# Sigmoid attention followed by a top-4 gated mixture-of-experts layer

A Trainium2 kernel in raw Bass, and a series of changes to it. Each change is traced through the code, then its result is given.

The kernel first walks over B batches, computing normalised sigmoid attention, router logits and top-4 choices, and stores token rows in `t_rows`, starting outputs in `out` and per-expert entries in `list_rows`. It then walks over blocks of 128 listed tokens, expert by expert, through `over_experts`. Pool gathers each block's rows into `xg`, or block 1's into `xg_second`, and adds weighted results into `out`; the scalar and vector engines split rows and weights into high and low float32r parts; the tensor engine transposes and multiplies. SP loads raw weights and biases; the split weights and the biases alternate between an even and an odd place per expert. Every engine runs its own program, and semaphores such as `gathered`, `xs_hi_ready`, `hi_ready` and `b_mm` order writers against readers.

## The inputs

The reference program's inputs, by name, type and shape:

~~~text
x: float32 [8, 256, 512]
ctx_2048: float32 [8, 256, 512]
g_xattn: float32 [1]
g_ffn: float32 [1]
L0_ffn_norm_w: float32 [512]
L0_ffn_gate_w: float32 [16, 512]
L0_ffn_gate_b: float32 [16]
L0_ffn_w1: float32 [16, 1024, 512]
L0_ffn_b1: float32 [16, 1024]
L0_ffn_w2: float32 [16, 512, 512]
L0_ffn_b2: float32 [16, 512]
~~~

## The kernel

This version passes the check below. Parts that the changes do not touch are left out, as marked.

~~~python
from contextlib import ExitStack
import concourse.bass as bass
from concourse import mybir
ALU = mybir.AluOpType
ACT = mybir.ActivationFunctionType
AX = mybir.AxisListType
F32 = mybir.dt.float32
F32R = mybir.dt.float32r
I32 = mybir.dt.int32
U32 = mybir.dt.uint32
P = 128
TOPK = 4
LIMIT = 7.0
ALPHA = 1.702
EPS = 1e-5
DMA = 16
PIECE = 512
def gated_attention_moe(nc, x, ctx_k, ctx_v, gates_in, norm_w, gate_wt, gate_b, w_cat, b_cat, out):
    T, H = x.shape
    B = ctx_v.shape[0]
    S = T // B
    E = gate_b.shape[0]
    I = H
    J = S // P
    KT = H // P
    WCOLS = w_cat.shape[2]
    W1COLS = KT * 2 * I
    NP1 = W1COLS // PIECE
    NPW = WCOLS // PIECE
    SHARE = NPW // 3
    PER_LOAD = 2
    LOADS = NPW // PER_LOAD
    BPE = T // P
    CAP = E * BPE
    MAXB = T * TOPK // P + E
    MAXG = MAXB + 5
    PAIRS = J * TOPK
    t_rows = nc.dram_tensor("t_rows", [T + P, H], F32, kind="Internal").ap()
    list_rows = nc.dram_tensor("list_rows", [P * CAP, 2], F32, kind="Internal").ap()
    with ExitStack() as ctx:
        def sb(name, shape, dt=F32, stack=ctx):
            return stack.enter_context(nc.sbuf_tensor(name, shape, dt))
        def sem(name):
            return ctx.enter_context(nc.semaphore(name))
# ... lines 45 to 57 left out
        iota_i = sb("iota_i", [P, MAXG], I32)
        iota_g = sb("iota_g", [P, MAXG])
        tok_i = sb("tok_i", [P, PAIRS], I32)
        pad_i = sb("pad_i", [P, 1], I32)
        zeros = sb("zeros", [P, H])
        lists = sb("lists", [P, CAP + 3, 2])
        last_block = sb("last_block", [P, E], I32)
        block_col = sb("block_col", [P, MAXG], I32)
        raw = sb("raw", [P, WCOLS])
        w_hi = [sb("w_hi_even", [P, WCOLS], F32R), None]
        w_lo = [sb("w_lo_even", [P, WCOLS], F32R), None]
        bias = sb("bias", [P, 2, 3 * H])
        first_list = sb("first_list", [P, 2, 2])
        first_i = sb("first_i", [P, 1], I32)
        gather_idx = sb("gather_idx", [P, 1], U32)
        add_idx = sb("add_idx", [P, 1], U32)
        add_gate = sb("add_gate", [P, 1])
        first_idx = sb("first_idx", [P, 2], U32)
        xg = sb("xg", [P, H])
        xg_second = sb("xg_second", [P, H])
        xs_hi = sb("xs_hi", [P, H], F32R)
        xs_lo = sb("xs_lo", [P, H], F32R)
        xt_hi = sb("xt_hi", [P, KT, P], F32R)
        xt_lo = sb("xt_lo", [P, KT, P], F32R)
        up_a = sb("up_a", [P, I])
        up_m = sb("up_m", [P, I])
        up_b = sb("up_b", [P, I])
        up_s = sb("up_s", [P, I])
        up_u = sb("up_u", [P, I])
        hid = sb("hid", [P, I])
        hid_hi = sb("hid_hi", [P, I], F32R)
        hid_lo = sb("hid_lo", [P, I], F32R)
        ht_hi = sb("ht_hi", [P, KT, P], F32R)
        ht_lo = sb("ht_lo", [P, KT, P], F32R)
        y_sb = sb("y_sb", [P, H])
        y_out = sb("y_out", [P, H])
        a = ExitStack()
# ... lines 95 to 114 left out
        top = sb("top", [P, J, 8], F32, a)
        top_i = sb("top_i", [P, J, 8], U32, a)
        top_f = sb("top_f", [P, J, TOPK], F32, a)
        diff = sb("diff", [P, J, TOPK], F32, a)
# ... lines 119 to 144 left out
        ps = [ctx.enter_context(nc.psum_tensor(f"bank{i}", [P, 512], F32)) for i in range(8)]
# ... lines 146 to 158 left out
        pads_out = sem("pads_out")
        spare_out = sem("spare_out")
        spare_ready = sem("spare_ready")
        x_in, k_in, v_in = sem("x_in"), sem("k_in"), sem("v_in")
        vec = sem("vec")
        pool_own = sem("pool_own")
        norm_ready, z_ready = sem("norm_ready"), sem("z_ready")
        radicand_ready, root_ready, q_ready = sem("radicand_ready"), sem("root_ready"), sem("q_ready")
# ... lines 167 to 170 left out
        base_ready, t_ready = sem("base_ready"), sem("t_ready")
        base_out, t_out = sem("base_out"), sem("t_out")
        tt_mm, tt_ready = sem("tt_mm"), sem("tt_ready")
        logit_mm, diff_ready, sig_ready = sem("logit_mm"), sem("diff_ready"), sem("sig_ready")
# ... lines 175 to 177 left out
        list_out, list_in = sem("list_out"), sem("list_in")
        first_in, first_ready = sem("first_in"), sem("first_ready")
        count_mm, table_ready = sem("count_mm"), sem("table_ready")
        pool_gate = sem("pool_gate")
        raw_in = [sem(f"raw_in{k}") for k in range(LOADS)]
        bias_in = sem("bias_in")
        hi_ready, lo_ready = sem("hi_ready"), sem("lo_ready")
        gathered = sem("gathered")
        xs_hi_ready, xs_lo_ready = sem("xs_hi_ready"), sem("xs_lo_ready")
        xt_mm, xt_ready = sem("xt_mm"), sem("xt_ready")
        a_mm, b_mm, a_read, b_read = sem("a_mm"), sem("b_mm"), sem("a_read"), sem("b_read")
        m_ready, sg_ready, hid_ready = sem("m_ready"), sem("sg_ready"), sem("hid_ready")
        hid_hi_ready, hid_lo_ready = sem("hid_hi_ready"), sem("hid_lo_ready")
        ht_mm, ht_ready = sem("ht_mm"), sem("ht_ready")
        y_mm, y_ready, yo_ready = sem("y_mm"), sem("y_ready"), sem("yo_ready")
        add_args, added = sem("add_args"), sem("added")
        x_v = x.rearrange("(b j p) h -> b p j h", j=J, p=P)
        k_v = ctx_k.rearrange("(b j p) h -> b p j h", j=J, p=P)
        v_v = ctx_v.rearrange("b (n p) s -> b p n s", p=P)
        out_v = out[0:T, :].rearrange("(b j p) h -> b p j h", j=J, p=P)
        t_v = t_rows[0:T, :].rearrange("(b j p) h -> b p j h", j=J, p=P)
        def wait_past(eng, s, value):
            if not isinstance(value, int) or value > 0:
                eng.wait_ge(s, value)
        def entries_of(b):
            own = isinstance(b, int) and b == B - 1
            return places[own], entries[own]
        def rows_of(g):
            return xg_second if isinstance(g, int) and g == 1 else xg
        def at(view, b):
            return view[bass.ds(b, 1)].squeeze(0) if not isinstance(b, int) else view[b]
        def over_experts(eng, block, alone=None):
            def more(e, parity, nth, start, end):
                with eng.If(start < end):
                    if alone is None or nth == 3:
                        with eng.Fori(start, end) as before:
                            block(e, parity, before + 1, before, 3)
                    else:
                        block(e, parity, start + 1, start, nth)
                        more(e, parity, nth + 1, start + 1, end)
                if alone is not None and nth < 3:
                    with eng.If(end <= start):
                        alone(e, parity, nth)
            def expert(e, parity):
                before = eng.value_load(last_block[0:1, bass.ds(e - 1, 1)], min_val=0, max_val=MAXB)
                end = eng.value_load(last_block[0:1, bass.ds(e, 1)], min_val=0, max_val=MAXB)
                block(e, parity, before + 1, before, 0)
                more(e, parity, 1, before + 1, end)
            block(0, 0, 0, None, 0)
            eng.wait_ge(table_ready, 1)
            end = eng.value_load(last_block[0:1, 0:1], min_val=0, max_val=MAXB)
            more(0, 0, 1, 0, end)
            with eng.Fori(1, E - 1, 2) as e:
                expert(e, 1)
                expert(e + 1, 0)
            expert(E - 1, (E - 1) % 2)
            return eng.value_load(last_block[0:1, E - 1:E], min_val=0, max_val=MAXB)
        block_ = ctx.enter_context(nc.Block())
        @block_.sync
        def _(sp):
            def load_raw(e, parts):
                for k in parts:
                    c = slice(k * PER_LOAD * PIECE, (k + 1) * PER_LOAD * PIECE)
                    sp.dma_start(raw[:, c], w_cat[bass.ds(e, 1), :, c].squeeze(0)).then_inc(raw_in[k], DMA)
            def load_bias(e, parity):
                sp.dma_start(bias[:, parity, :], b_cat[bass.ds(e, 1), :].squeeze(0).partition_broadcast(P)
                             ).then_inc(bias_in, DMA)
            sp.dma_start(x_sb[:, 0], at(x_v, 0)).then_inc(x_in, DMA)
# ... lines 246 to 252 left out
            def load_x(b):
                sp.wait_ge(x_in, DMA * b)
                sp.dma_start(x_sb[:, bass.ds(b % 4, 1)].squeeze(1), at(x_v, b)).then_inc(x_in, DMA)
            def load_k(b):
                sp.wait_ge(s_mm[KT - 1], b)
                sp.dma_start(k_sb[:], at(k_v, b)).then_inc(k_in, DMA)
            def load_v(b):
                sp.wait_ge(o_mm[J - 1], b)
                sp.dma_start(v_sb[:], at(v_v, b)).then_inc(v_in, DMA)
            def stores(b):
                sp.wait_ge(t_ready, J * (b + 1))
                sp.dma_start(at(t_v, b), t_sb[:]).then_inc(t_out, DMA)
                sp.wait_ge(base_ready, b + 1)
                sp.dma_start(at(out_v, b), base[:]).then_inc(base_out, DMA)
# ... lines 267 to 271 left out
            sp.wait_ge(dve_const, 1)
            sp.dma_start(t_rows[T:T + P, :], zeros[:]).then_inc(spare_out, DMA)
            sp.dma_start(out[T:T + P, :], zeros[:]).then_inc(spare_out, DMA)
            load_k(1)
            load_v(1)
            with sp.Fori(1, B - 3) as b:
                load_k(b + 1)
                stores(b - 1)
# ... lines 280 to 287 left out
            sp.wait_ge(list_out, DMA * PAIRS * (B - 2))
            sp.dma_start(first_list[:], list_rows.rearrange("(p c) w -> p c w", p=P)[:, 0:2, :]
                         ).then_inc(first_in, DMA)
            stores(B - 2)
            stores(B - 1)
            sp.wait_ge(list_out, DMA * PAIRS * B)
            sp.dma_start(lists[:, 0:CAP, :], list_rows.rearrange("(p c) w -> p c w", p=P)).then_inc(list_in, DMA)
            sp.wait_ge(table_ready, 1)
            load_bias(1, 1)
            for k in range(LOADS):
                sp.wait_ge(gathered, (2 if k < 2 else 3) * DMA)
                sp.wait_ge(hi_ready, (k + 1) * PER_LOAD)
                sp.wait_ge(lo_ready, (k + 1) * PER_LOAD)
                load_raw(1, [k])
            def expert_loads(e, parity, last_prev):
                sp.wait_ge(y_ready, last_prev + 2)
                load_bias(e + 1, 1 - parity)
            def raw_loads(e):
                for k in range(LOADS):
                    sp.wait_ge(hi_ready, NPW * (e + 1) + (k + 1) * PER_LOAD)
                    sp.wait_ge(lo_ready, NPW * (e + 1) + (k + 1) * PER_LOAD)
                    load_raw(e + 2, [k])
            raw_loads(0)
            with sp.Fori(1, E - 3, 2) as e:
                for k, parity in ((0, 1), (1, 0)):
                    sp.sem_inc(sp_gate, 1)
                    before = sp.value_load(last_block[0:1, bass.ds(e + k - 1, 1)], min_val=0, max_val=MAXB)
                    expert_loads(e + k, parity, before)
                    raw_loads(e + k)
# ... lines 317 to 322 left out
        def _(pool):
# ... lines 324 to 330 left out
            pool.iota(iota_i[:], pattern=[[1, MAXG]], base=0, channel_multiplier=0)
            pool.iota(tok_i[:], pattern=[[P, J], [0, TOPK]], base=0, channel_multiplier=1)
            pool.iota(pad_i[:], pattern=[[0, 1]], base=T, channel_multiplier=1).then_inc(pool_const, 1)
            def scatter_entries(b):
                pool.wait_ge(entry_ready, b + 1)
                pool.sem_inc(pool_gate, 1)
                place, entry = entries_of(b)
                for j in range(J):
                    for k in range(TOPK):
                        pool.indirect_dma_start(
                            out=list_rows, out_offset=bass.IndirectOffsetOnAxis(
                                ap=place[:, j, k:k + 1].bitcast(U32), axis=0),
                            in_=entry[:, j, k, :], in_offset=None).then_inc(list_out, DMA)
            pool.wait_ge(pads_out, DMA)
            scatter_entries(0)
            with pool.Fori(1, B - 2) as b:
                scatter_entries(b)
            def column(g):
                return pool.value_load(block_col[0:1, bass.ds(g, 1)], min_val=0, max_val=CAP + 2)
            def gather_first(columns):
                pool.tensor_copy(first_idx[:], columns).then_inc(pool_own, 2)
                pool.wait_ge(pool_own, 2)
                for k, rows in enumerate((xg, xg_second)):
                    pool.indirect_dma_start(
                        out=rows[:], out_offset=None, in_=t_rows,
                        in_offset=bass.IndirectOffsetOnAxis(ap=first_idx[:, k:k + 1], axis=0)).then_inc(gathered, DMA)
            def gather(g):
                c = column(g)
                pool.wait_ge(gathered, DMA * g)
                pool.sem_inc(pool_gate, 1)
                pool.tensor_copy(gather_idx[:], lists[:, bass.ds(c, 1), 0]).then_inc(pool_own, 1)
                read = 1 if isinstance(g, int) and g == 2 else g
                pool.wait_ge(xs_hi_ready, read)
                pool.wait_ge(xs_lo_ready, read)
                pool.wait_ge(pool_own, g + 1)
                pool.sem_inc(pool_gate, 1)
                pool.indirect_dma_start(
                    out=xg[:], out_offset=None, in_=t_rows,
                    in_offset=bass.IndirectOffsetOnAxis(ap=gather_idx[:], axis=0)).then_inc(gathered, DMA)
            def add_rows(g):
                c = column(g)
                pool.wait_ge(added, DMA * (g + 1))
                pool.sem_inc(pool_gate, 1)
                pool.tensor_copy(add_idx[:], lists[:, bass.ds(c, 1), 0])
                pool.tensor_copy(add_gate[:], lists[:, bass.ds(c, 1), 1]).then_inc(add_args, 1)
                pool.wait_ge(add_args, g + 1)
                pool.wait_ge(yo_ready, g + 2)
                pool.sem_inc(pool_gate, 1)
                pool.indirect_dma_start(
                    out=out, out_offset=bass.IndirectOffsetOnAxis(ap=add_idx[:], axis=0),
                    in_=y_out[:], in_offset=None, compute_op=ALU.add).then_inc(added, DMA)
            pool.wait_ge(first_in, DMA)
            pool.wait_ge(first_ready, 1)
            pool.wait_ge(t_out, DMA * (B - 1))
            pool.wait_ge(spare_out, 2 * DMA)
            tokens = pool.value_load(first_i[0:1, 0:1], min_val=0, max_val=T)
            with pool.If(tokens >= 2 * P):
                gather_first(first_list[:, :, 0])
            scatter_entries(B - 2)
            scatter_entries(B - 1)
            pool.wait_ge(base_out, DMA * B)
            pool.tensor_copy(add_idx[:], pad_i[:]).then_inc(spare_ready, 1)
            pool.wait_ge(spare_ready, 1)
            pool.indirect_dma_start(
                out=out, out_offset=bass.IndirectOffsetOnAxis(ap=add_idx[:], axis=0),
                in_=zeros[:], in_offset=None, compute_op=ALU.add).then_inc(added, DMA)
            pool.wait_ge(list_in, DMA)
            pool.wait_ge(table_ready, 1)
            pool.wait_ge(t_out, DMA * B)
            with pool.If(tokens < 2 * P):
                gather_first(lists[:, 0:2, 0])
            gather(2)
            def block(e, parity, g, before, nth):
                if before is not None:
                    add_rows(before)
                gather(g + 3)
            last = over_experts(pool, block)
            add_rows(last)
            pool.wait_ge(added, DMA * (last + 2))
            pool.wait_ge(gathered, DMA * (last + 4))
        @block_.scalar
        def _(act):
            def split_hi(e, parity, k):
                c = slice(k * PIECE, (k + 1) * PIECE)
                act.wait_ge(raw_in[k // PER_LOAD], DMA * (e + 1))
                act.activation(w_hi[parity][:, c], raw[:, c], ACT.Copy).then_inc(hi_ready, 1)
            def roots(r):
                act.wait_ge(radicand_ready, r + 1)
                act.activation(root[:], radicand[:], ACT.Sqrt).then_inc(root_ready, 1)
            def x_of(b, j):
                if isinstance(b, int):
                    return x_sb[:, b % 4, j, :]
                return x_sb[:, bass.ds(b % 4, 1), j, :].squeeze(1)
            def q_rows(b):
                act.wait_ge(norm_ready, b + 1)
                wait_past(act, s_mm[KT - 1], b)
                for j in range(J):
                    ins = act.activation(q[:, j, :], x_of(b, j), ACT.Identity, scale=inverse[:, 0, j:j + 1],
                                         bias=shift[:, 0, j:j + 1])
                ins.then_inc(q_ready, 1)
            def z_rows(b):
                act.wait_ge(norm_ready, b + 3)
                wait_past(act, t_ready, J * b)
                for j in range(J):
                    act.activation(z[:, j, :], x1[:, j, :], ACT.Identity, scale=inverse[:, 1, j:j + 1],
                                   bias=shift[:, 1, j:j + 1]).then_inc(z_ready, 1)
            def base_rows(b):
                wait_past(act, base_out, DMA * b)
                for j in range(J):
                    ins = act.activation(base[:, j, :], x1[:, j, :], ACT.Identity, scale=base_scale[:, j:j + 1],
                                         bias=base_shift[:, j:j + 1])
                ins.then_inc(base_ready, 1)
            def sigmoids(b, ns):
                for n in ns:
                    act.wait_ge(s_mm[n], b + 1)
                    if n == 0:
                        wait_past(act, o_mm[J - 1], b)
                    act.activation(score[:, n, :], ps_s[n % 3][:], ACT.Sigmoid, scale=float(S) ** -0.5
                                   ).then_inc(s_sig[n], 1)
            def turned_out(b):
                wait_past(act, logit_mm, b)
                for j in range(J):
                    act.wait_ge(tt_mm, J * b + j + 1)
                    act.activation(t_t[:, j].rearrange("p k t -> p (k t)"), ps_t[j][:], ACT.Copy
                                   ).then_inc(tt_ready, 1)
            def gate_sigmoid(b):
                act.wait_ge(diff_ready, b + 1)
                act.activation(sig[:], diff[:], ACT.Sigmoid).then_inc(sig_ready, 1)
# ... lines 459 to 465 left out
            act.wait_ge(ident_ready, 1)
            act.activation(ident_r[:], ident[:], ACT.Copy).then_inc(ident_r_ready, 1)
            act.wait_ge(pool_const, 3)
            act.activation(upper_r[:], upper[:], ACT.Copy)
            act.wait_ge(dve_const, 1)
            act.activation(ones_r[:], ones[:], ACT.Copy).then_inc(count_const, 1)
            def round_(b, q_row=True, pieces=()):
                sigmoids(b, [0])
                roots(b + 1)
                z_rows(b - 1)
                sigmoids(b, range(1, KT))
                turned_out(b - 1)
                if q_row:
                    q_rows(b + 1)
                base_rows(b - 1)
                for k in pieces:
                    split_hi(0, 0, k)
                gate_sigmoid(b - 1)
            round_(1)
            with act.Fori(2, B - 2) as b:
                round_(b)
            round_(B - 2, pieces=range(NPW // 2))
            round_(B - 1, False, pieces=range(NPW // 2, NPW))
            roots(B + 1)
            z_rows(B - 1)
            turned_out(B - 1)
            base_rows(B - 1)
            gate_sigmoid(B - 1)
            def rows_hi(g):
                act.wait_ge(gathered, DMA * (max(g, 1) + 1 if isinstance(g, int) else g + 1))
                wait_past(act, xt_mm, g)
                act.activation(xs_hi[:], rows_of(g)[:], ACT.Copy).then_inc(xs_hi_ready, 1)
            def rows_turned(g):
                act.wait_ge(xt_mm, g + 1)
                wait_past(act, b_mm, g)
                act.activation(xt_hi[:].rearrange("p k t -> p (k t)"), ps_x_hi, ACT.Copy)
                act.activation(xt_lo[:].rearrange("p k t -> p (k t)"), ps_x_lo, ACT.Copy).then_inc(xt_ready, 1)
            act.sem_inc(ht_ready, 1)
            act.sem_inc(yo_ready, 1)
            rows_hi(0)
            rows_turned(0)
            rows_hi(1)
            def hidden_turned(g):
                act.wait_ge(ht_mm, g + 1)
                act.activation(ht_hi[:].rearrange("p k t -> p (k t)"), ps_h_hi, ACT.Copy)
                act.activation(ht_lo[:].rearrange("p k t -> p (k t)"), ps_h_lo, ACT.Copy).then_inc(ht_ready, 1)
            def scale_rows(g):
                act.wait_ge(y_ready, g + 2)
                act.wait_ge(add_args, g + 1)
                act.wait_ge(added, DMA * (g + 1))
                act.activation(y_out[:], y_sb[:], ACT.Copy, scale=add_gate[:, 0:1]).then_inc(yo_ready, 1)
            def split_some(e, parity, nth, first, end):
                if nth < 3 and not (isinstance(e, int) and e == E - 1):
                    for k in range(nth * SHARE + first, nth * SHARE + end):
                        split_hi(e + 1, 1 - parity, k)
            def block(e, parity, g, before, nth):
                if nth == 0 and before is not None:
                    act.wait_ge(b_mm, before + 1)
                early, late = (0, 0) if before is None else (2, SHARE)
                split_some(e, parity, nth, 0, early)
                if before is not None:
                    hidden_turned(before)
                act.wait_ge(m_ready, g + 1)
                act.activation(up_s[:], up_m[:], ACT.Sigmoid, scale=ALPHA).then_inc(sg_ready, 1)
                split_some(e, parity, nth, early, late)
                rows_turned(g + 1)
                act.wait_ge(hid_ready, g + 1)
                act.activation(hid_hi[:], hid[:], ACT.Copy).then_inc(hid_hi_ready, 1)
                rows_hi(g + 2)
                if before is not None:
                    scale_rows(before)
                split_some(e, parity, nth, late, SHARE)
            def alone(e, parity, nth):
                split_some(e, parity, nth, 0, SHARE)
            last = over_experts(act, block, alone)
            hidden_turned(last)
            scale_rows(last)
        @block_.vector
        def _(dve):
            class Own:
                def __init__(self):
                    self.base, self.k = 0, 0
                def next_round(self, base):
                    self.base, self.k = base, 0
            own = Own()
            def link(ins, gate=False):
                own.k += 1
                ins.then_inc(vec, 1)
                dve.wait_ge(vec, own.base + own.k)
                if gate:
                    dve.sem_inc(dve_gate, 1)
# ... lines 557 to 564 left out
            dve.tensor_copy(pads[:, :, 0], pad_i[:].broadcast_to([P, CAP])).then_inc(pads_ready, 1)
            dve.memset(lists[:, CAP:CAP + 3, :], 0.0)
            link(dve.tensor_copy(col_g[:, 0:1], pad_i[:]))
            link(dve.tensor_copy(lists[:, CAP:CAP + 3, 0], col_g[:, 0:1].broadcast_to([P, 3])))
            def x_of(b, j):
                if isinstance(b, int):
                    return x_sb[:, b % 4, j, :]
                return x_sb[:, bass.ds(b % 4, 1), j, :].squeeze(1)
            def norm_stats(which, src):
                for j in range(J):
                    ins = dve.bn_stats(stats[:, which, j, :], src(j))
                link(ins, gate=True)
                for j in range(J):
                    ins = dve.bn_aggr(mv[:, which, j, :], stats[:, which, j, :])
                link(ins)
            def q_stats(b):
                dve.wait_ge(x_in, DMA * (b + 1))
                norm_stats(0, lambda j: x_of(b, j))
            def radicands():
                dve.tensor_scalar(radicand[:, 0, :], mv[:, 0, :, 1], EPS, None, ALU.add)
                link(dve.tensor_scalar(radicand[:, 1, :], mv[:, 1, :, 1], EPS, None, ALU.add))
                dve.scalar_tensor_tensor(out=radicand[:, 2, :], in0=radicand[:, 1, :], scalar=EPS,
                                         in1=mv[:, 1, :, 1], op0=ALU.mult, op1=ALU.add).then_inc(radicand_ready, 1)
            def inverses(r, only_q=False):
                dve.wait_ge(root_ready, r + 1)
                link(dve.reciprocal(inverse[:], root[:]))
                wait_past(dve, q_ready, min(r, B) if isinstance(r, int) else r)
                dve.scalar_tensor_tensor(out=shift[:], in0=mv[:, :, :, 0], scalar=-1.0, in1=inverse[:, 0:2, :],
                                         op0=ALU.mult, op1=ALU.mult).then_inc(norm_ready, 1)
                if only_q:
                    return
                wait_past(dve, base_ready, r - 2)
                dve.tensor_scalar(base_scale[:], inverse[:, 1, :], tanh_g[:, 1:2], 1.0, ALU.mult, ALU.add)
# ... lines 598 to 612 left out
            def token_rows(b):
                wait_past(dve, t_out, DMA * b)
                wait_past(dve, tt_mm, J * b)
                for j in range(J):
                    dve.wait_ge(z_ready, J * b + j + 1)
                    dve.scalar_tensor_tensor(out=t_sb[:, j, :], in0=z[:, j, :], scalar=rrms[:, j:j + 1],
                                             in1=norm_w_bc[:], op0=ALU.mult, op1=ALU.mult).then_inc(t_ready, 1)
            def choose(b):
# ... lines 621 to 624 left out
                for j in range(J):
                    ins = dve.max(top[:, j, :], logits[:, j, :])
                link(ins, gate=True)
                dve.tensor_tensor(diff[:], top[:, :, 0:TOPK], top[:, :, 0:1].broadcast_to([P, J, TOPK]),
                                  ALU.subtract).then_inc(diff_ready, 1)
                for j in range(J):
                    ins = dve.max_index(top_i[:, j, :], top[:, j, :], logits[:, j, :])
                link(ins)
                link(dve.tensor_copy(top_f[:], top_i[:, :, 0:TOPK]))
                link(dve.tensor_tensor(hot[:], iota_e[:].unsqueeze(1).unsqueeze(1).broadcast_to([P, J, TOPK, E]),
                                       top_f[:].unsqueeze(3).broadcast_to([P, J, TOPK, E]), ALU.is_equal))
                with nc.allow_low_precision(reason="zeros and ones are exact"):
                    dve.tensor_reduce(chosen[:], hot[:].rearrange("p j k e -> p j e k"), AX.X, ALU.add
                                      ).then_inc(chosen_ready, 1)
            def weigh(b):
# ... lines 640 to 645 left out
                place, entry = entries_of(b)
                if entry is entries[0]:
                    wait_past(dve, list_out, DMA * PAIRS * b)
                dve.scalar_tensor_tensor(out=entry[:, :, :, 1], in0=ex[:], scalar=tanh_g[:, 1:2],
# ... lines 650 to 652 left out
            def enter(b):
                dve.wait_ge(rank_mm, b + 1)
                link(dve.tensor_tensor(
                    hot_rank[:], hot[:], ps_r[:, J * E:2 * J * E].rearrange("p (j e) -> p j e", j=J)
                    .unsqueeze(2).broadcast_to([P, J, TOPK, E]), ALU.mult))
                link(dve.tensor_reduce(rank[:], hot_rank[:], AX.X, ALU.add))
                link(dve.tensor_copy(rank_i[:], rank[:]))
                link(dve.tensor_scalar(row_i[:], rank_i[:], P - 1, None, ALU.bitwise_and))
                dve.tensor_copy(row_f[:], row_i[:])
                link(dve.tensor_scalar(rank_i[:], rank_i[:], P.bit_length() - 1, None, ALU.logical_shift_right))
                link(dve.tensor_copy(col_f[:], rank_i[:]))
                link(dve.scalar_tensor_tensor(out=col_f[:], in0=top_f[:], scalar=float(BPE), in1=col_f[:],
                                              op0=ALU.mult, op1=ALU.add))
                link(dve.scalar_tensor_tensor(out=row_f[:], in0=row_f[:], scalar=float(CAP), in1=col_f[:],
                                              op0=ALU.mult, op1=ALU.add))
                dve.tensor_copy(entries_of(b)[0][:], row_f[:]).then_inc(entry_ready, 1)
                dve.tensor_scalar(tok_f[:], tok_f[:], float(S), None, ALU.add)
                for j in range(J):
                    ins = dve.tensor_tensor(carry[:], carry[:].bitcast(F32), chosen[:, j, :].bitcast(F32), ALU.add)
                    if j < J - 1:
                        link(ins)
                ins.then_inc(carry_ready, 1)
            def split_lo(e, parity, k):
                c = slice(k * PIECE, (k + 1) * PIECE)
                dve.wait_ge(hi_ready, NPW * e + k + 1)
                dve.tensor_tensor(w_lo[parity][:, c], raw[:, c], w_hi[parity][:, c].bitcast(F32), ALU.subtract
                                  ).then_inc(lo_ready, 1)
            link(dve.memset(mv[:], 1.0))
# ... lines 681 to 706 left out
            round_(2)
            with dve.Fori(3, B - 2) as b:
                own.next_round(dve.snap(b * links + (start - 2 * links)))
                round_(b)
                assert own.k == links, own.k
            own.next_round(start + (B - 4) * links)
            round_(B - 2, False, pieces=range(NPW // 2))
            round_(B - 1, False, pieces=range(NPW // 2, NPW))
            attended(B - 1)
            radicands()
            weigh(B - 2)
            inverses(B + 1)
            token_rows(B - 1)
            dve.wait_ge(rank_mm, B - 1)
            dve.tensor_copy(first_i[:], ps_r[:, J * E:J * E + 1]).then_inc(first_ready, 1)
            enter(B - 2)
            choose(B - 1)
            weigh(B - 1)
            enter(B - 1)
            def rows_lo(g):
                dve.wait_ge(xs_hi_ready, g + 1)
                dve.tensor_tensor(xs_lo[:], rows_of(g)[:], xs_hi[:].bitcast(F32), ALU.subtract).then_inc(xs_lo_ready, 1)
            rows_lo(0)
            dve.wait_ge(count_mm, 1)
            link(dve.tensor_scalar(n_f[:], ps_r[:, 0:E], float(P - 1), None, ALU.add))
            link(dve.tensor_copy(n_i[:], n_f[:]))
            link(dve.tensor_scalar(n_i[:], n_i[:], P.bit_length() - 1, None, ALU.logical_shift_right))
            link(dve.tensor_copy(n_f[:], n_i[:]))
            link(dve.tensor_scalar(n_f[:], n_f[:], 1.0, None, ALU.max))
            link(dve.tensor_tensor_scan(n_end[:], ones[:, 0:E], n_f[:], 0.0, ALU.mult, ALU.add))
            link(dve.tensor_scalar(skip[:], n_end[:], -1.0, None, ALU.add))
            dve.tensor_copy(last_block[:], skip[:])
            link(dve.tensor_scalar(n_f[:], n_f[:], -1.0, float(BPE), ALU.mult, ALU.add))
            link(dve.tensor_tensor(passed[:], iota_g[:].unsqueeze(2).broadcast_to([P, MAXG, E]),
                                   n_end[:].unsqueeze(1).broadcast_to([P, MAXG, E]), ALU.is_ge))
            link(dve.tensor_tensor(passed[:], passed[:], n_f[:].unsqueeze(1).broadcast_to([P, MAXG, E]), ALU.mult))
            link(dve.tensor_reduce(col_g[:], passed[:, :, 0:E - 1], AX.X, ALU.add))
            link(dve.tensor_tensor(col_g[:], col_g[:], iota_g[:], ALU.add))
            dve.tensor_copy(block_col[:], col_g[:]).then_inc(table_ready, 1)
            start_b = own.base + own.k
            links_b = 3
            dve.sem_inc(y_ready, 1)
            def out_rows(g, parity):
                dve.wait_ge(y_mm, g + 1)
                dve.wait_ge(yo_ready, g + 1)
                dve.tensor_tensor(y_sb[:], ps_y[:], bias[:, parity, 2 * I:], ALU.add).then_inc(y_ready, 1)
            def split_some(e, parity, nth, first, end):
                if nth < 3 and not (isinstance(e, int) and e == E - 1):
                    for k in range(nth * SHARE + first, nth * SHARE + end):
                        split_lo(e + 1, 1 - parity, k)
            def block(e, parity, g, before, nth):
                own.next_round(start_b if before is None else dve.snap(g * links_b + start_b))
                if before is None:
                    rows_lo(1)
                if nth == 0:
                    dve.wait_ge(bias_in, DMA * (e + 1))
                dve.wait_ge(a_mm, g + 1)
                link(dve.tensor_tensor(up_a[:], ps_a[:], bias[:, parity, 0:I], ALU.add))
                dve.tensor_scalar(up_m[:], up_a[:], LIMIT, None, ALU.min).then_inc(m_ready, 1)
                early = 0 if before is None else SHARE - 1
                split_some(e, parity, nth, 0, early)
                dve.wait_ge(b_mm, g + 1)
                link(dve.tensor_tensor(up_b[:], ps_b[:], bias[:, parity, I:2 * I], ALU.add))
                link(dve.tensor_scalar(up_b[:], up_b[:], LIMIT, -LIMIT, ALU.min, ALU.max))
                dve.scalar_tensor_tensor(out=up_u[:], in0=up_b[:], scalar=1.0, in1=up_m[:],
                                         op0=ALU.add, op1=ALU.mult).then_inc(b_read, 1)
                dve.wait_ge(sg_ready, g + 1)
                dve.wait_ge(b_read, g + 1)
                dve.tensor_tensor(hid[:], up_u[:], up_s[:], ALU.mult).then_inc(hid_ready, 1)
                if before is not None:
                    out_rows(before, 1 - parity if nth == 0 else parity)
                dve.wait_ge(hid_hi_ready, g + 1)
                dve.tensor_tensor(hid_lo[:], hid[:], hid_hi[:].bitcast(F32), ALU.subtract).then_inc(hid_lo_ready, 1)
                rows_lo(g + 2)
                split_some(e, parity, nth, early, SHARE)
            def alone(e, parity, nth):
                split_some(e, parity, nth, 0, SHARE)
            last = over_experts(dve, block, alone)
            out_rows(last, (E - 1) % 2)
        @block_.tensor
        def _(pe):
# ... lines 788 to 800 left out
            def attend(b, j):
                if j == 0:
                    pe.wait_ge(v_in, DMA * (b + 1))
                    wait_past(pe, x1_ready, b)
                for n in range(KT):
                    pe.wait_ge(s_sig[n], b + 1)
                    ins = pe.matmul(ps_o[j][:], v_sb[:, n, j * P:(j + 1) * P], score[:, n, :],
                                    start=n == 0, stop=n == KT - 1)
                ins.then_inc(o_mm[j], 1)
            def turn_t(b):
                for j in range(J):
                    pe.wait_ge(t_ready, J * b + j + 1)
                    wait_past(pe, tt_ready, J * b)
                    for k in range(KT):
                        ins = pe.transpose(ps_t[j][:, k * P:(k + 1) * P], t_sb[:, j, k * P:(k + 1) * P], ident[:])
                    ins.then_inc(tt_mm, 1)
            def router(b):
                wait_past(pe, logit_read, b)
                pe.wait_ge(carry_ready, b + 1)
                for j in range(J):
                    pe.wait_ge(tt_ready, J * b + j + 1)
                    for k in range(KT):
                        ins = pe.matmul(ps_r[:, j * E:(j + 1) * E], t_t[:, j, k, :], gate_wt_sb[:, k, :],
                                        start=k == 0, stop=k == KT - 1)
                ins.then_inc(logit_mm, 1)
# ... lines 826 to 851 left out
            round_(1, False)
            with pe.Fori(2, B) as b:
                round_(b)
            ranks(B - 2)
# ... lines 856 to 860 left out
            def turn(dst_hi, dst_lo, src_hi, src_lo):
                for dst, src in ((dst_hi, src_hi), (dst_lo, src_lo)):
                    for k in range(KT):
                        c = slice(k * P, (k + 1) * P)
                        ins = pe.transpose(dst[:, c], src[:, c], ident_r[:])
                return ins
            def turn_rows(g):
                pe.wait_ge(xs_hi_ready, g + 1)
                pe.wait_ge(xs_lo_ready, g + 1)
                wait_past(pe, xt_ready, g)
                turn(ps_x_hi, ps_x_lo, xs_hi, xs_lo).then_inc(xt_mm, 1)
            def turn_hidden(g):
                pe.wait_ge(hid_hi_ready, g + 1)
                pe.wait_ge(hid_lo_ready, g + 1)
                pe.wait_ge(ht_ready, g + 1)
                turn(ps_h_hi, ps_h_lo, hid_hi, hid_lo).then_inc(ht_mm, 1)
            def product(dst, hi, lo, wh, wl, col, step):
                n = 0
                for k in range(KT):
                    c = slice(col + k * step, col + k * step + 512)
                    for lhs, rhs in ((hi, wh), (hi, wl), (lo, wh)):
                        ins = pe.matmul(dst[:], lhs[:, k, :], rhs[:, c], start=n == 0, stop=n == 3 * KT - 1)
                        n += 1
                return ins
            def down(g, parity):
                pe.wait_ge(ht_ready, g + 2)
                pe.wait_ge(y_ready, g + 1)
                product(ps_y, ht_hi, ht_lo, w_hi[parity], w_lo[parity], W1COLS, H).then_inc(y_mm, 1)
            turn_rows(0)
            def block(e, parity, g, before, nth):
                if nth == 0:
                    pe.wait_ge(hi_ready, NPW * e + NP1)
                    pe.wait_ge(lo_ready, NPW * e + NP1)
                pe.wait_ge(xt_ready, g + 1)
                wait_past(pe, m_ready, g)
                product(ps_a, xt_hi, xt_lo, w_hi[parity], w_lo[parity], 0, 2 * I).then_inc(a_mm, 1)
                if before is not None:
                    turn_hidden(before)
                wait_past(pe, b_read, g)
                product(ps_b, xt_hi, xt_lo, w_hi[parity], w_lo[parity], I, 2 * I).then_inc(b_mm, 1)
                turn_rows(g + 1)
                if before is not None:
                    down(before, 1 - parity if nth == 0 else parity)
                if nth == 0:
                    pe.wait_ge(hi_ready, NPW * (e + 1))
                    pe.wait_ge(lo_ready, NPW * (e + 1))
# ... lines 907 to 909 left out
def kernel(**inputs):
# ... lines 911 to 918 left out
    B, S, H = x.shape
# ... lines 920 to 923 left out
    arrays = {
# ... lines 925 to 930 left out
        "in_gate_b": np.asarray(inputs["L0_ffn_gate_b"]),
        "in_w": np.concatenate([w1, w2], axis=2),
        "in_b": np.concatenate([b1, np.asarray(inputs["L0_ffn_b2"])], axis=1),
    }
    arrays = {k: np.ascontiguousarray(v) for k, v in arrays.items()}
    nc = bacc.Bacc("TRN2", target_bir_lowering=False, num_devices=1)
    args = [nc.dram_tensor(k, v.shape, mybir.dt.from_np(v.dtype), kind="ExternalInput").ap()
            for k, v in arrays.items()]
    out = nc.dram_tensor("out_rows", [B * S + 128, H], F32, kind="ExternalOutput").ap()
    gated_attention_moe(nc, *args, out)
    r = run_bass_kernel_spmd(nc, [arrays], core_ids=[0])
    return r.results[0]["out_rows"][:B * S].reshape(B, S, H)
~~~

## The check

Each version is built for the chip and then run in the instruction-level simulator with its race detector on. The run must end, and the outputs must be finite and agree with the reference within bounds. A version can fail by a data race (a PSUM bank conflict among them), a semaphore race, a deadlock, NaN or inf, wrong values, a read of memory that it has not written, or a refusal by the build. The simulator fills memory that was never written with NaN and refuses most reads of bytes that still belong to an earlier tile.

## Change 1, to the kernel above

~~~diff
--- before.py
+++ after.py
@@ -345,23 +345,19 @@
             scatter_entries(0)
             with pool.Fori(1, B - 2) as b:
                 scatter_entries(b)
+            pool.wait_ge(first_in, DMA)
+            scatter_entries(B - 2)
             def column(g):
                 return pool.value_load(block_col[0:1, bass.ds(g, 1)], min_val=0, max_val=CAP + 2)
-            def gather_first(columns):
-                pool.tensor_copy(first_idx[:], columns).then_inc(pool_own, 2)
-                pool.wait_ge(pool_own, 2)
-                for k, rows in enumerate((xg, xg_second)):
-                    pool.indirect_dma_start(
-                        out=rows[:], out_offset=None, in_=t_rows,
-                        in_offset=bass.IndirectOffsetOnAxis(ap=first_idx[:, k:k + 1], axis=0)).then_inc(gathered, DMA)
-            def gather(g):
-                c = column(g)
-                pool.wait_ge(gathered, DMA * g)
+            def gather(g, source=None):
+                if source is None:
+                    c = column(g)
+                    source = lists[:, bass.ds(c, 1), 0]
+                wait_past(pool, gathered, DMA * g)
                 pool.sem_inc(pool_gate, 1)
-                pool.tensor_copy(gather_idx[:], lists[:, bass.ds(c, 1), 0]).then_inc(pool_own, 1)
-                read = 1 if isinstance(g, int) and g == 2 else g
-                pool.wait_ge(xs_hi_ready, read)
-                pool.wait_ge(xs_lo_ready, read)
+                pool.tensor_copy(gather_idx[:], source).then_inc(pool_own, 1)
+                wait_past(pool, xs_hi_ready, g)
+                wait_past(pool, xs_lo_ready, g)
                 pool.wait_ge(pool_own, g + 1)
                 pool.sem_inc(pool_gate, 1)
                 pool.indirect_dma_start(
@@ -379,15 +375,15 @@
                 pool.indirect_dma_start(
                     out=out, out_offset=bass.IndirectOffsetOnAxis(ap=add_idx[:], axis=0),
                     in_=y_out[:], in_offset=None, compute_op=ALU.add).then_inc(added, DMA)
-            pool.wait_ge(first_in, DMA)
+            pool.wait_ge(t_out, DMA * B)
+            pool.wait_ge(spare_out, 2 * DMA)
             pool.wait_ge(first_ready, 1)
-            pool.wait_ge(t_out, DMA * (B - 1))
-            pool.wait_ge(spare_out, 2 * DMA)
             tokens = pool.value_load(first_i[0:1, 0:1], min_val=0, max_val=T)
             with pool.If(tokens >= 2 * P):
-                gather_first(first_list[:, :, 0])
-            scatter_entries(B - 2)
+                gather(0, first_list[:, 0:1, 0])
             scatter_entries(B - 1)
+            with pool.If(tokens >= 2 * P):
+                gather(1, first_list[:, 1:2, 0])
             pool.wait_ge(base_out, DMA * B)
             pool.tensor_copy(add_idx[:], pad_i[:]).then_inc(spare_ready, 1)
             pool.wait_ge(spare_ready, 1)
@@ -396,9 +392,9 @@
                 in_=zeros[:], in_offset=None, compute_op=ALU.add).then_inc(added, DMA)
             pool.wait_ge(list_in, DMA)
             pool.wait_ge(table_ready, 1)
-            pool.wait_ge(t_out, DMA * B)
             with pool.If(tokens < 2 * P):
-                gather_first(lists[:, 0:2, 0])
+                gather(0)
+                gather(1)
             gather(2)
             def block(e, parity, g, before, nth):
                 if before is not None:
@@ -492,9 +488,9 @@
             base_rows(B - 1)
             gate_sigmoid(B - 1)
             def rows_hi(g):
-                act.wait_ge(gathered, DMA * (max(g, 1) + 1 if isinstance(g, int) else g + 1))
+                act.wait_ge(gathered, DMA * (g + 1))
                 wait_past(act, xt_mm, g)
-                act.activation(xs_hi[:], rows_of(g)[:], ACT.Copy).then_inc(xs_hi_ready, 1)
+                act.activation(xs_hi[:], xg[:], ACT.Copy).then_inc(xs_hi_ready, 1)
             def rows_turned(g):
                 act.wait_ge(xt_mm, g + 1)
                 wait_past(act, b_mm, g)
@@ -504,7 +500,6 @@
             act.sem_inc(yo_ready, 1)
             rows_hi(0)
             rows_turned(0)
-            rows_hi(1)
             def hidden_turned(g):
                 act.wait_ge(ht_mm, g + 1)
                 act.activation(ht_hi[:].rearrange("p k t -> p (k t)"), ps_h_hi, ACT.Copy)
@@ -527,6 +522,8 @@
                     hidden_turned(before)
                 act.wait_ge(m_ready, g + 1)
                 act.activation(up_s[:], up_m[:], ACT.Sigmoid, scale=ALPHA).then_inc(sg_ready, 1)
+                if before is None:
+                    rows_hi(1)
                 split_some(e, parity, nth, early, late)
                 rows_turned(g + 1)
                 act.wait_ge(hid_ready, g + 1)
@@ -725,7 +722,7 @@
             enter(B - 1)
             def rows_lo(g):
                 dve.wait_ge(xs_hi_ready, g + 1)
-                dve.tensor_tensor(xs_lo[:], rows_of(g)[:], xs_hi[:].bitcast(F32), ALU.subtract).then_inc(xs_lo_ready, 1)
+                dve.tensor_tensor(xs_lo[:], xg[:], xs_hi[:].bitcast(F32), ALU.subtract).then_inc(xs_lo_ready, 1)
             rows_lo(0)
             dve.wait_ge(count_mm, 1)
             link(dve.tensor_scalar(n_f[:], ps_r[:, 0:E], float(P - 1), None, ALU.add))
@@ -756,8 +753,6 @@
                         split_lo(e + 1, 1 - parity, k)
             def block(e, parity, g, before, nth):
                 own.next_round(start_b if before is None else dve.snap(g * links_b + start_b))
-                if before is None:
-                    rows_lo(1)
                 if nth == 0:
                     dve.wait_ge(bias_in, DMA * (e + 1))
                 dve.wait_ge(a_mm, g + 1)
@@ -765,6 +760,8 @@
                 dve.tensor_scalar(up_m[:], up_a[:], LIMIT, None, ALU.min).then_inc(m_ready, 1)
                 early = 0 if before is None else SHARE - 1
                 split_some(e, parity, nth, 0, early)
+                if before is None:
+                    rows_lo(1)
                 dve.wait_ge(b_mm, g + 1)
                 link(dve.tensor_tensor(up_b[:], ps_b[:], bias[:, parity, I:2 * I], ALU.add))
                 link(dve.tensor_scalar(up_b[:], up_b[:], LIMIT, -LIMIT, ALU.min, ALU.max))
~~~

The change gathers the first two blocks' rows one after the other into `xg` with `gather(0)` and `gather(1)`, moves `scatter_entries` calls around them, and moves `rows_hi(1)` into the first block and `rows_lo(1)` further down in it. Two things are to be checked: whether each gather overwrites `xg` only after `rows_hi` and `rows_lo` have read the previous rows, and whether the first block's waits form no cycle across the engines.

`gather(g)` waits for `gathered` at 16g and for `xs_hi_ready` and `xs_lo_ready` at g before it writes `xg`. The readers `rows_hi(g)` and `rows_lo(g)` add 1 each, so `gather(1)` follows both reads of block 0 and `gather(2)` both of block 1. One gather is in flight at a time, so 16, 32 and 48 each mean one landing. The moved `scatter_entries(B - 2)` stands behind `first_in`.

The branch `tokens < 2 * P` awaits `table_ready`, which in the kernel above too is raised only after `rows_lo(0)`; that kernel ends, so the check takes the early branch.

There `gather(1)` also follows `scatter_entries(B - 1)`, whose `entry_ready` comes from `enter(B - 1)`, before `rows_lo(0)`. In the first block `a_mm` and `b_mm` need no rows but block 0's. `a_mm` leads to `m_ready`, the sigmoid and `rows_hi(1)`; `rows_lo(1)` follows at `xs_hi_ready` 2, then `turn_rows(1)` and `rows_turned(1)`. `rows_hi(2)` needs `gather(2)`, whose two counts of 2 already stand. No wait in this chain depends on a later line of its own engine's program.

Verdict: it passes the check.

Result: the version passed the check.

## Change 2, on top of change 1

~~~diff
--- before.py
+++ after.py
@@ -72,9 +72,7 @@
         gather_idx = sb("gather_idx", [P, 1], U32)
         add_idx = sb("add_idx", [P, 1], U32)
         add_gate = sb("add_gate", [P, 1])
-        first_idx = sb("first_idx", [P, 2], U32)
         xg = sb("xg", [P, H])
-        xg_second = sb("xg_second", [P, H])
         xs_hi = sb("xs_hi", [P, H], F32R)
         xs_lo = sb("xs_lo", [P, H], F32R)
         xt_hi = sb("xt_hi", [P, KT, P], F32R)
@@ -202,8 +200,6 @@
         def entries_of(b):
             own = isinstance(b, int) and b == B - 1
             return places[own], entries[own]
-        def rows_of(g):
-            return xg_second if isinstance(g, int) and g == 1 else xg
         def at(view, b):
             return view[bass.ds(b, 1)].squeeze(0) if not isinstance(b, int) else view[b]
         def over_experts(eng, block, alone=None):
~~~

The change deletes the buffers `first_idx` and `xg_second` and the helper `rows_of`. Two things are to be checked: whether no remaining line of any engine's program names one of the three, and whether the buffers allocated after them, including those that reuse the space of stack `a`, stay correctly ordered and aligned at their new addresses.

In the version it starts from, Pool's `gather` copies its indices to `gather_idx` and writes `xg[:]`, while `rows_hi` and `rows_lo` both read `xg[:]`. `gather_first`, which used `first_idx` and filled `xg_second`, is already absent. The one printed use of `xg_second` left is the body of `rows_of`, which has no printed caller and goes with it. No printed engine program names a deleted object.

The deletions free 8 bytes and 4 * H bytes per partition, both multiples of 4. The printed buffers are F32, F32R, I32 or U32, and the Trainium skill's page "SBUF — State Buffer" asks that an operand start at a multiple of its element size, so alignment holds. Order comes from semaphores rather than addresses. `top_f`, in stack `a`, is read by `enter(B - 1)` inside a `link` that is waited on. The odd weight buffers, `None` when `a` opens, are first written in the scalar and vector engines' first blocks, after `m_ready` reaches 1, which the vector engine raises later than that `link`. The diff touches no wait, and both deleted buffers are allocated before `a` opens, so in a stack of allocations the buffers of `a` and those that take its space later move by the same amount.

Verdict: it passes the check.

Result: the version passed the check.

## Change 3, to the kernel above

~~~diff
--- before.py
+++ after.py
@@ -534,9 +534,8 @@
                 rows_hi(g + 2)
                 if before is not None:
                     scale_rows(before)
-                split_some(e, parity, nth, late, SHARE)
-            def alone(e, parity, nth):
-                split_some(e, parity, nth, 0, SHARE)
+            def alone(e, parity, share):
+                split_some(e, parity, share, 0, SHARE)
             last = over_experts(act, block, alone)
             hidden_turned(last)
             scale_rows(last)
~~~

The change removes the last `split_some` call from the scalar engine's `block` and renames the third parameter of its `alone` to `share`. Two things are to be checked: whether `over_experts` passes that argument to `alone` by position, and whether the remaining `split_some` calls of `block` cover pieces 0 to `SHARE` of each share for every value of `before`, so that `hi_ready` reaches every awaited count.

`over_experts` calls `alone(e, parity, nth)` with three positional arguments, so the parameter named `share` receives the same number. That place holds.

In the scalar engine's `block`, `early, late = (0, 0) if before is None else (2, SHARE)`. With a `before`, the two remaining calls cover pieces 0 to 2 and 2 to `SHARE`. Without one, both cover 0 to 0. `block(0, 0, 0, None, 0)` has none, so pieces 0 to `SHARE` - 1 of expert 1 never reach `w_hi[1]`.

The vector engine's matching block still ends with pieces 0 to `SHARE`. Its `split_lo(1, 1, 0)` waits for `hi_ready` at NPW + 1. The rounds gave NPW, and the scalar engine's next step, share 1, adds the next count for piece `SHARE`. The wait passes, and the subtraction reads `w_hi[1][:, 0:512]`, bytes never written as part of that buffer, which the check refuses. `hi_ready` is also `SHARE` counts short after expert 0, but the tensor engine's waits for expert 1 need `lo_ready` from these same subtractions, so the read comes first.

Verdict: it reads memory that it has not written, or goes out of bounds.

Result: the version read memory that it had not written, or went out of bounds.

~~~text
RuntimeError: Attempt to read data for sbuf tensor w_hi_odd (id: 104) accessed memory that's potentially conflicting with
  - x_sb (line 42, 
~~~

## Change 4, to the kernel above

~~~diff
--- before.py
+++ after.py
@@ -492,7 +492,7 @@
             base_rows(B - 1)
             gate_sigmoid(B - 1)
             def rows_hi(g):
-                act.wait_ge(gathered, DMA * (max(g, 1) + 1 if isinstance(g, int) else g + 1))
+                act.wait_ge(gathered, DMA * (g + 1))
                 wait_past(act, xt_mm, g)
                 act.activation(xs_hi[:], rows_of(g)[:], ACT.Copy).then_inc(xs_hi_ready, 1)
             def rows_turned(g):
~~~

The change lowers the count of `gathered` that `rows_hi(0)` awaits from two DMAs' worth to one, leaving the other calls' counts as they were. Two things are to be checked: whether `gathered` at `DMA` means that all rows of `xg` have landed while both DMAs of `gather_first` increment it, and whether `rows_lo(0)`, which waits only on `xs_hi_ready`, reads `xg` after that landing.

`gather_first` issues two indirect DMAs in a row, the first into `xg` and the second into `xg_second`. Each carries `.then_inc(gathered, DMA)`, with DMA = 16, and no wait stands between them. The Trainium skill's page "DMA: Bandwidth & Descriptors" says that on the GpSimd path all 16 engines post one increment per DMA, and that two DMAs in flight on one semaphore can fill each other's count.

With g = 0 the new wait is `gathered` at 16 * (0 + 1) = 16. If eight engines have finished their shares of both DMAs and the other eight have finished neither, the count is 8 * 2 = 16, and half of the shares of `xg` are missing. The count of 16 therefore does not name the first DMA, and the wait in `rows_hi(0)` is a semaphore race.

`rows_lo(0)` awaits only `xs_hi_ready` at 1, which `rows_hi(0)` raises after that same wait. It has no wait on `gathered` of its own, so its read of `xg` is ordered after the landing no better than the copy into `xs_hi`.

Verdict: it fails with a semaphore race.

Result: the version failed with a semaphore race.

~~~text
SemaphoreRace: Activation (I-1574) waits for semaphore $164 gathered >= 16, which can be met by Pool (I-508) (incremented it to 16) and also by Pool (I-511) (incremented it to 32): on hardware the wait may pass after either.
~~~

## Change 5, to the kernel above

~~~diff
--- before.py
+++ after.py
@@ -359,7 +359,7 @@
                 pool.wait_ge(gathered, DMA * g)
                 pool.sem_inc(pool_gate, 1)
                 pool.tensor_copy(gather_idx[:], lists[:, bass.ds(c, 1), 0]).then_inc(pool_own, 1)
-                read = 1 if isinstance(g, int) and g == 2 else g
+                read = 1 if isinstance(g, int) else g
                 pool.wait_ge(xs_hi_ready, read)
                 pool.wait_ge(xs_lo_ready, read)
                 pool.wait_ge(pool_own, g + 1)
~~~

The change makes `gather` await a count of 1 on `xs_hi_ready` and `xs_lo_ready` for every Python integer `g`, where before only `g == 2` did. Two things are to be checked: whether `gather(2)` needs only the first rows of `xg` to have been read, and whether every other integer `g` that `block` passes through `over_experts` overwrites `xg` only after `rows_hi` and `rows_lo` have read its previous rows.

`gather_first` puts block 0's rows in `xg` and block 1's in `xg_second`, and `rows_of(1)` returns `xg_second`. When `gather(2)` writes `xg`, the only earlier readers of that buffer are `rows_hi(0)` and `rows_lo(0)`, which bring `xs_hi_ready` and `xs_lo_ready` to 1. A count of 1 is enough there.

The other integer is 3: Pool's first call, `block(0, 0, 0, None, 0)`, runs `gather(g + 3)`. By then `xg` holds block 2's rows. Their readers are `rows_hi(2)` and `rows_lo(2)`, which raise the two counts to 3, but `read` is now 1, a count reached since block 0.

The remaining waits of `gather(3)` are `gathered` at 48, which says that `gather(2)` has landed, and `pool_own` at 4, which is Pool's own copy. Neither involves a reader. `rows_hi(2)` needs the same 48 and also `xt_mm` at 2, from `turn_rows(1)`. While it waits there, the DMA of `gather(3)` may write `xg`, so that write is unordered against the scalar engine's read.

Verdict: it fails with a data race.

Result: the version failed with a data race.

~~~text
RaceCondition: Single-core race (core 0)
WRITE(xg) without proper synchronization with prior op READ(xg) which is Activation instruction #139, but this WRITE is only synchronized with Activation instructions through #131. The current op is SDMA packets on SWDGE queue 0 (qPoolDynamic) engines 0,1,2,3,4,5,6,7,8,9,10,11,12,13,14,15 (#68 on engine 0).
Prior Instruction I-1591 : ACT Activation wait:S[xt_mm]>=2 out=[dt.float32r@xs_hi_set:[[512, 128], [1, 512]]] in=[dt.float32@xg_set:[[512, 128], [1, 512]], 0, 1, 0] func=ActivationFunctionType.Copy  update:S[xs_hi_ready]++1
[cut]
~~~
